# A change to a kernel

A Trainium2 kernel in raw Bass. Each change is traced through the code before it is run; then its result is given, and at the end why.

## The inputs

From the reference program:

~~~python
kernel_name = 'mk_decoder_preln_d1_seqx_r4_104d21'
~~~

The reference program's inputs, by name, type and shape:

~~~text
x: float32 [8, 512, 256]
ctx_1024: float32 [8, 512, 256]
mask_BxSxS2_ik1: int32 [8, 512, 512]
L0_attn_ln_g: float32 [256]
L0_attn_ln_b: float32 [256]
L0_attn_w_qkvb: float32 [256, 1024]
L0_attn_b_qkvb: float32 [1024]
L0_attn_w_out: float32 [256, 256]
L0_attn_b_out: float32 [256]
L0_xattn_gamma: float32 [256]
L0_xattn_beta: float32 [256]
L0_ffn_ln_g: float32 [256]
L0_ffn_ln_b: float32 [256]
L0_ffn_w1: float32 [1024, 256]
L0_ffn_w2: float32 [256, 1024]
~~~

## The kernel

This version passes the check below. Parts that the changes do not touch are left out, as marked.

~~~python
import math
from contextlib import ExitStack
import numpy as np
import concourse.bass as bass
from concourse import mybir
F32 = mybir.dt.float32
BF16 = mybir.dt.bfloat16
I32 = mybir.dt.int32
ALU = mybir.AluOpType
ACT = mybir.ActivationFunctionType
AX = mybir.AxisListType
P = 128
B, S, D = 8, 512, 256
NH, HD = 16, 16
NW = S // P
NT = B * NW
DC = D // P
FF = 1024
FC = FF // P
# ... lines 20 to 26 stand in the diff
LN_EPS = 1e-5
NORM_EPS = 1e-6
NEG = -9000000000000000.0
ROUND = 12582912.0
BITS = 31
BLOCK = (18, 17)
SAMPLES, SAMPLE, SAMPLE_EVERY = (5, 8), (48, 96), (48, 256)
# ... lines 34 to 41 left out
X_GROUPS = [(0, 2), (2, 8), (8, 14), (14, NCK)]
# ... lines 43 to 45 left out
ORDER = [(0, 0), (0, 1), (0, 2), (1, 0), (1, 1), (1, 2), (0, 3), (1, 3)] + [(b, w) for b in range(2, B) for w in range(NW)]
# ... lines 47 to 80 left out
    at = np.float32(1.0 - 0.005) * np.float32(n - 1)
# ... lines 82 to 84 left out
class Chain:
    def __init__(self, engine, sem):
        self.engine, self.sem, self.k = engine, sem, 0
    def issue(self, instruction):
        self.k += 1
        instruction.then_inc(self.sem, 1)
        return self.k
    def need(self, place):
        self.engine.wait_ge(self.sem, place)
    def __call__(self, instruction):
        self.need(self.issue(instruction))
    def restart(self):
        self.engine.sem_clear(self.sem)
        self.k = 0
def decoder(nc, x, ctx, mask, ln_g, ln_b, w_qkvb, b_qkvb, w_out, b_out, x_gamma, x_beta,
# ... lines 100 to 105 left out
    with ExitStack() as stack:
        def sb(name, shape, dt=F32):
            return stack.enter_context(nc.sbuf_tensor(name, shape, dt))
        def sem(name):
            return stack.enter_context(nc.semaphore(name))
# ... lines 111 to 132 left out
        columns = sb("columns", [P, 6 * DC])
# ... lines 134 to 141 left out
        at = [0]
# ... lines 143 to 150 left out
        after_loads = at[0]
        wraw = [arena[:, k * 2 * FF:(k + 1) * 2 * FF].rearrange("p (c n) -> p c n", c=(FC, DC)[k]) for k in range(2)]
        at[0] = after_loads
        cbuf = take(NH * 48)
        sq = take(CW)
# ... lines 156 to 161 stand in the diff
        prod = take(1024)
        PF = [PR[:, 0:1024], take(1024)]
        red = take(128)
        assert at[0] - third >= NW * (D + S)
        sexp_flat, kexp_flat, wq_flat = take(NH * P), take(NH // 2 * P), take(DC * 4 * D)
        sexp = sexp_flat.rearrange("p (h n) -> p h n", h=NH)
        kexp = kexp_flat.rearrange("p (b n) -> p b n", b=NH // 2)
# ... lines 169 to 174 left out
        for c0, m0 in ((third, third + NW * D), (betas_at, betas_at + 4 * CW + NH * P)):
# ... lines 176 to 185 left out
        at[0] = 0
# ... lines 187 to 194 left out
        at[0] = 0
        padded = take_work(9 * 2 * CW).rearrange("p (r z) -> p r z", z=2 * CW)
        kq = [padded[:, 2 * k + 1, :] for k in range(4)]
# ... lines 198 to 200 left out
        qe = take_work(2 * CW).rearrange("p (f e t) -> p f e t", f=DC, e=2)
        ust = take_work(2 * D).rearrange("p (e n) -> p e n", e=2)
# ... lines 203 to 206 left out
        at[0] = 0
# ... lines 208 to 238 left out
        two, two_g = a_few(2), a_few(2)
# ... lines 240 to 242 left out
        at[0] = 0
# ... lines 244 to 264 left out
        ps = [stack.enter_context(nc.psum_tensor(f"ps{k}", [P, 512], F32)) for k in range(4)]
# ... lines 266 to 272 left out
        (consts, dve, pool_own, tern_ready, tern_T, tern_out, abs_ready, abs_sum,
         stat_ready, biases_ready, factors_ready, rounded, bounded, x_sums) = [sem(n) for n in (
             "consts dve pool_own tern_ready tern_T tern_out abs_ready abs_sum "
             "stat_ready biases_ready factors_ready rounded bounded x_sums").split()]
        w_in, vec_in, vec_T, vec_ready, wo_in, wraw_in, const_in = (
            sem(n) for n in "w_in vec_in vec_T vec_ready wo_in wraw_in const_in".split())
        x_in = [sem(f"x_in{k}") for k in range(len(X_GROUPS))]
        xs_in = [sem(f"xs_in{k}") for k in range(4)]
        (u_done, ut_ready, far_used, pre2, prod1, prod2, sexp_dve, kt_ready, rn_ready, k_ready, c_ready, x_done) = [
            sem(n) for n in ("u_done ut_ready far_used pre2 prod1 prod2 sexp_dve kt_ready rn_ready k_ready c_ready "
                             "x_done").split()]
        (sexp_act, upd_out, ust_ready, kexp_ready, att_out, kraw_ready, oT_ready, dq_ready, beta_ready, nT_ready, qe_ready,
         xn_ready, xr_ready) = [sem(n) for n in (
             "sexp_act upd_out ust_ready kexp_ready att_out kraw_ready oT_ready dq_ready beta_ready nT_ready qe_ready "
             "xn_ready xr_ready").split()]
        (s_mm, uT_mm, g1_mm, g2_mm, ret_mm, rn_T, att_mm, k_mm, q_mm, beta_mm, n_mm, o_mm, w_mm, xn_T) = [
            sem(n) for n in ("s_mm uT_mm g1_mm g2_mm ret_mm rn_T att_mm k_mm q_mm beta_mm n_mm o_mm w_mm "
                             "xn_T").split()]
        att_masked, xb_ready, seeded, half_masked, pool_chain = (sem(n) for n in "att_masked xb_ready seeded half_masked pool_chain".split())
        ctx_in = [sem(f"ctx_in{k}") for k in range(4)]
        (ctx_T, ctxT_ready, q_ready, q_T, qT_ready, logit_mm, logit_ready, prob_ready,
         prob_T, probT_ready, pv_ready, y_ready) = [sem(n) for n in (
             "ctx_T ctxT_ready q_ready q_T qT_ready logit_mm logit_ready prob_ready "
             "prob_T probT_ready pv_ready y_ready").split()]
        (hq_ready, hq_T, hqT_ready, up_mm, act_own, gabs,
         gr_ready, gc_ready, ga_ready, gd_ready, down_mm, out_ready, stored) = [sem(n) for n in (
             "hq_ready hq_T hqT_ready up_mm act_own gabs "
             "gr_ready gc_ready ga_ready gd_ready down_mm out_ready stored").split()]
        yn_ready, hr_ready, hs_ready, tok_mm, picked, cand_ready = [sem(n) for n in "yn_ready hr_ready hs_ready tok_mm picked cand_ready".split()]
        mixed_out, key_copied = sem("mixed_out"), sem("key_copied")
        last_known, q_early, att_moments, hid_moments, last_moments, xbeta_late = [
            sem(n) for n in "last_known q_early att_moments hid_moments last_moments xbeta_late".split()]
        (means_known, squares_known, q_known, yn_known, hn_known, hn_ready, xbeta_ready, y_scaled, x2_ready, h_scaled,
         h_ready, h_last, habs_ready, cand_taken) = [sem(n) for n in (
             "means_known squares_known q_known yn_known hn_known hn_ready xbeta_ready y_scaled x2_ready h_scaled "
             "h_ready h_last habs_ready cand_taken").split()]
        found = sem("found")
        part = [sem(f"part{k}") for k in range(2)]
        whole = [sem(f"whole{k}") for k in range(2)]
        slow_part = [sem(f"slow_part{k}") for k in range(2)]
        slow_whole = [sem(f"slow_whole{k}") for k in range(2)]
        slow_own = [sem(f"slow_own{k}") for k in range(2)]
        scale_ready = [sem(f"scale_ready{k}") for k in range(2)]
# ... lines 316 to 319 left out
        def logit_bank(n):
            return (ps[1][:, :], psG[:, 512:1024], ps[0][:, :])[n % 3]
# ... lines 322 to 336 left out
        def load_x(engine, k, b):
            first, last = X_GROUPS[k]
            rows = x[b:b + 1, first * CT:last * CT, :].rearrange("a (n t) d -> t (a n) d", t=CT)
            engine.dma_start(xc[b * CT:(b + 1) * CT, first:last, :], rows).then_inc(x_in[k], 16)
        @block.sync
        def _(sp):
# ... lines 343 to 358 left out
            for j in range(NCK):
# ... lines 360 to 364 left out
                if j == NCK - 2:
                    sp.wait_ge(ret_mm, NCK)
                    for t, vec in ((xg_s, x_gamma), (xb_s, x_beta), (fg_s, f_g), (fb_s, f_b)):
                        sp.dma_start(t[:, :], everywhere(vec)).then_inc(const_in, 16)
                if j == NCK - 1:
                    sp.wait_ge(u_done, NCK)
                    context(2)
                sp.wait_ge(x_done, j + 1)
                for b in range(B):
                    sp.dma_start(xs[c * CT:(c + 1) * CT, w * B + b, :], xc[b * CT:(b + 1) * CT, j, :]).then_inc(xs_in[w], 16)
            sp.wait_ge(o_mm, NCK)
# ... lines 376 to 386 left out
        def _(pool):
# ... lines 388 to 390 left out
            G.memset(ones[:, :], 1.0).then_inc(consts, 1)
            pool.wait_ge(pool_own, 2)
            blocks = block16[:, :].rearrange("p (h i) -> p h i", h=NH // DC)
            G.affine_select(out=blocks, in_=blocks, compare_op=ALU.is_ge, fill=0.0, base=0,
                            pattern=[[-HD, NH // DC], [0, HD]], channel_multiplier=1).then_inc(pool_own, 1)
            pool.wait_ge(pool_own, 3)
            G.affine_select(out=blocks, in_=blocks, compare_op=ALU.is_ge, fill=0.0, base=HD - 1,
                            pattern=[[HD, NH // DC], [0, HD]], channel_multiplier=-1).then_inc(consts, 1)
            G.affine_select(out=ident[:, :], in_=ident[:, :], compare_op=ALU.not_equal, fill=1.0,
                            base=0, pattern=[[-1, P]], channel_multiplier=1).then_inc(consts, 1)
            pool.wait_ge(consts, 3)
            G.tensor_copy(ident_b[:, :], ident[:, :]).then_inc(consts, 1)
            G.memset(cbuf, 0.0).then_inc(consts, 1)
            for k in range(5):
                G.memset(padded[:, 2 * k, :], 0.0).then_inc(consts, 1)
            G.memset(kexp.rearrange("p b n -> p (b n)"), 0.0).then_inc(consts, 1)
            G.memset(sexp.rearrange("p h n -> p (h n)"), 0.0).then_inc(consts, 1)
            G.memset(ust.rearrange("p e n -> p (e n)"), 0.0).then_inc(consts, 1)
            G.memset(G3, 0.0).then_inc(consts, 1)
            pool.wait_ge(consts, 14)
# ... lines 411 to 425 stand in the diff
                ss, root, length = nrm
                own(G.tensor_scalar(length, ss, NORM_EPS * NORM_EPS, None, ALU.max))
                own(G.tensor_tensor(root, length, half, ALU.pow))
                pool.wait_ge(rn_T, m)
                G.tensor_copy(rn_wide.rearrange("p (h d) -> p h d", d=HD),
                              root.rearrange("p (h a) -> p h a", a=1).broadcast_to([P, NH, HD])).then_inc(rn_ready, 1)
            def x_added(j):
                pool.wait_ge(mixed_out, j + 1)
# ... lines 434 to 439 left out
            def row_norms(w):
                cols = slice(w * B, (w + 1) * B)
# ... lines 442 to 444 left out
                G.tensor_tensor(qs[:, cols], qs[:, cols], qr[:, cols], ALU.mult).then_inc(q_known, 1)
# ... lines 446 to 503 left out
            def roots(first, end, root, gain, floor, shift, ready):
# ... lines 505 to 507 left out
                G.tensor_tensor(shift[:, first:end], s1[:, first:end], root[:, first:end], ALU.mult).then_inc(ready, 1)
# ... lines 509 to 542 left out
        def _(act):
            A = nc.scalar
            def state(j):
                act.wait_ge(s_mm, j)
                for heads in (slice(0, NH // 2), slice(NH // 2, NH)):
                    for r in range(2, 4):
                        rows = slice(32 * r, 32 * r + 32)
                        for e in range(2):
                            cols = slice(32 * r + HD * e, 32 * r + HD * e + HD)
# ... lines 552 to 555 left out
            def updates_out(j):
                act.wait_ge(u_done, j + 1)
                act.wait_ge(uT_mm, j)
                A.activation(upd.rearrange("p (h t) -> p h t", t=CT),
                             cbuf.rearrange("p (h s) -> p h s", s=48)[:, :, 0:CT], ACT.Copy).then_inc(upd_out, 1)
            def updates_turned(j):
                act.wait_ge(uT_mm, j + 1)
                act.wait_ge(o_mm, j)
                for e in range(2):
                    last = A.activation(ust[:, e, :].rearrange("p (h e d) -> p e h d", e=2, d=HD)[:, e],
                                        update_bank(j)[:, 0:D].rearrange("p (h e d) -> p e h d", e=2, d=HD)[:, e], ACT.Copy)
                last.then_inc(ust_ready, 1)
            def keys_spread(j):
                act.wait_ge(kt_ready, j + 1)
                act.wait_ge(s_mm, j)
                for r in range(4):
                    rows = slice(32 * r, 32 * r + 32)
# ... lines 573 to 583 stand in the diff
                for f in range(DC):
                    A.activation(kq[m % 4][:, f * P:(f + 1) * P], ps[1][:, f * P:(f + 1) * P], ACT.Identity,
                                 bias=bcol[:, DC + f:DC + f + 1])
                    last = A.activation(sq[:, f * P:(f + 1) * P], ps[1][:, f * P:(f + 1) * P], ACT.Square,
                                        bias=bcol[:, DC + f:DC + f + 1])
                last.then_inc(kraw_ready, 1)
            def key_sums_out(m):
                act.wait_ge(n_mm, m + 1)
                act.wait_ge(rn_ready, m)
                A.activation(nrm[0], ps[1][:, 0:NH], ACT.Copy, scale=-1.0).then_inc(seeded, 1)
            def key_copied_out(m):
                act.wait_ge(k_ready, m + 1)
                A.activation(ps[1][:, CW:2 * CW], kq[m % 4][:, 0:CW], ACT.Copy).then_inc(key_copied, 1)
            def mixed_copied(j):
                act.wait_ge(w_mm, j + 1)
                act.wait_ge(x_done, j)
                A.activation(mixed_s, ps[2][:, 0:D], ACT.Copy).then_inc(mixed_out, 1)
            def outputs_turned(j):
                act.wait_ge(o_mm, j + 1)
                act.wait_ge(w_mm, j)
                A.activation(oT.rearrange("p (h t) -> p h t", t=CT),
                             psR[j % 2][:, :].rearrange("p (h k t) -> p h k t", k=2, t=CT)[:, :, 1], ACT.Copy, scale=-1.0).then_inc(oT_ready, 1)
            def queries(m):
                act.wait_ge(q_mm, m + 1)
                for f in range(DC):
                    last = A.activation(kq[m % 4][:, CW + f * P:CW + (f + 1) * P], ps[2][:, f * P:(f + 1) * P], ACT.Identity,
                                        bias=bcol[:, f:f + 1])
                last.then_inc(dq_ready, 1)
            def betas(m):
                act.wait_ge(beta_mm, m + 1)
                for f in range(DC):
                    last = A.activation(beta[m % 4][:, f * P:(f + 1) * P], ps[0][:, f * P:(f + 1) * P], ACT.Sigmoid,
                                        bias=bcol[:, 3 * DC + f:3 * DC + f + 1])
                last.then_inc(beta_ready, 1)
            def scaled_by_feature(m):
                act.wait_ge(xn_T, m + 1)
                for c in range(DC):
                    last = A.activation(nT[m % 4][:, c, :], ps[0][:, c * P:(c + 1) * P], ACT.Identity,
# ... lines 622 to 628 stand in the diff
                                        ACT.Copy, scale=nparity[:, e:e + 1])
                last.then_inc(qe_ready, 1)
            def normed_x(i):
                act.wait_ge(stat_ready, [a <= i < b for a, b in STAT_GROUPS].index(True) + 1)
                if i >= 2:
# ... lines 634 to 641 left out
            def input_sums(k):
                first = 8 + 3 * k
# ... lines 644 to 651 left out
            def input_squares(k):
                first = 8 + 3 * k
# ... lines 654 to 684 left out
            def weights_turned(q):
                act.wait_ge(tern_T, q + 1)
                if q < 2:
                    A.activation(w1t[:, q, :], ps[q][:, :].bitcast(BF16), ACT.Copy).then_inc(tern_out, 1)
                else:
                    A.activation(flat(w2t[:, 4 * (q - 2):4 * (q - 2) + 4, :]), psT[q - 2].bitcast(BF16), ACT.Copy).then_inc(tern_out, 1)
            def row_sums(i):
# ... lines 692 to 695 left out
                A.activation(scrap[i % 2], xs[:, i, :], ACT.Copy, accum_out=s1[:, i:i + 1]).then_inc(act_own, 1)
            def row_means(w):
                act.wait_ge(act_own, (w + 1) * B)
                A.activation(qs[:, w * B:(w + 1) * B], s1[:, w * B:(w + 1) * B], ACT.Copy, scale=-1.0 / D).then_inc(means_known, 1)
# ... lines 700 to 727 left out
            def context_whole(b, c):
                act.wait_ge(ctx_T, DC * b + c + 1)
                A.activation(ctxT[b][:, c, :], context_bank(b, c), ACT.Copy).then_inc(ctxT_ready, 1)
            def context_piece(b, p):
# ... lines 732 to 734 left out
                A.activation(ctxT[b % 2][:, p // 2, p % 2 * D:p % 2 * D + D], piece_bank, ACT.Copy).then_inc(ctxT_ready, 1)
# ... lines 736 to 753 left out
            def query_turned(n):
# ... lines 755 to 757 left out
                A.activation(flat(nT[n % 2][:, :, :]), query_bank(n), ACT.Copy, scale=-1.0 / math.sqrt(D)).then_inc(qT_ready, 1)
# ... lines 759 to 764 left out
            def probabilities_turned(n):
# ... lines 766 to 768 left out
                A.activation(probT[n % 2], ps[prob_bank(n)][:, :], ACT.Copy).then_inc(probT_ready, 1)
# ... lines 770 to 790 left out
            def exists(i):
                return 0 <= i < NCK
# ... lines 793 to 797 left out
            act.wait_ge(consts, 1)
# ... lines 799 to 817 left out
            act.wait_ge(consts, CONSTS)
            early_tiles = iter(range(2 * B))
            for j in range(NCK + 1):
# ... lines 821 to 835 left out
                if j >= 1 and exists(j + 2):
                    key_sums_out(j + 2)
                if j == NCK:
# ... lines 839 to 842 left out
                if exists(j):
                    early_work(j)
                    early_stats(j)
                    for _ in range(QUERIES_AT.get(j, 0)):
                        early_query(next(early_tiles))
                    attention_out(j, 0)
                    attention_out(j, 1)
                if exists(m + 2):
# ... lines 851 to 858 stand in the diff
                    queries(m)
                    if j == 0:
                        input_sums(0)
                    if j < MOMENT_SLOTS:
                        input_squares(j)
                    betas(m)
                    keys(m)
                if m == NCK:
                    act.wait_ge(squares_known, 3 * B)
                    A.activation(scrap[0][:, 0:1], ones[:, 0:1], ACT.Exp)
                if exists(j - 1):
                    mixed_copied(j - 1)
                if j == NCK - 1:
# ... lines 872 to 906 left out
            def quantised(i):
# ... lines 908 to 910 left out
                A.activation(hq[i % 2][:, :], absb[i % 2][:, :], ACT.Copy, bias=-ROUND).then_inc(hq_ready, 1)
            def turned(i):
# ... lines 913 to 915 left out
                A.activation(hqT[i % 2][:, :], psT[i % 2].bitcast(BF16), ACT.Copy).then_inc(hqT_ready, 1)
            def gelu(i, f):
                n = i * FC + f
                act.wait_ge(up_mm, n + 1)
                A.activation(gT[:, n * 512:(n + 1) * 512], ps[n % 3][:, :], ACT.Gelu, scale=deq[:, 0:1]).then_inc(gabs, 1)
# ... lines 921 to 953 left out
        def _(v):
# ... lines 955 to 1029 left out
            def solve(j, between):
# ... lines 1031 to 1034 left out
                for t in range(1, CT):
# ... lines 1036 to 1042 left out
                    elif t % 4 == 2:
                        a = t // 4
                        part = prod[:, 0:NH * 8].rearrange("p (h t s) -> p h t s", t=2, s=4)
# ... lines 1046 to 1054 left out
                    else:
                        n, a = (8, 0) if t == 8 else (4, t // 8)
                        src = far if n == 8 else g2h[:, :, a].rearrange("p h (t s) -> p h t s", s=4)
                        part = prod[:, 0:NH * n * n].rearrange("p (h t s) -> p h t s", t=n, s=n)
# ... lines 1059 to 1073 left out
            def keys_normed(m):
                v.wait_ge(rn_T, m + 1)
                if m >= 2:
                    v.wait_ge(kraw_ready, min(m + 2, NCK))
# ... lines 1078 to 1112 left out
            def far_products(m):
                v.wait_ge(k_ready, m + 1)
                if m >= 2:
                    v.wait_ge(g1_mm, 2 * (m - 1))
                    v.wait_ge(key_copied, m - 1)
# ... lines 1118 to 1120 left out
            def near_products(m):
                v.wait_ge(g2_mm, m)
                v.wait_ge(k_ready, m + 1)
                if m >= 2:
                    v.wait_ge(key_copied, m - 1)
# ... lines 1126 to 1131 left out
            def state(j):
                v.wait_ge(s_mm, j)
                v.wait_ge(ret_mm, j)
                for heads in (slice(0, NH // 2), slice(NH // 2, NH)):
                    for r in range(2):
                        rows = slice(32 * r, 32 * r + 32)
# ... lines 1138 to 1142 left out
            def keys_turned(m):
                v.wait_ge(kexp_ready, m)
                V.transpose(kt, kq[m % 4][:, 0:CW]).then_inc(kt_ready, 1)
# ... lines 1146 to 1215 left out
            def exists(i):
                return 0 <= i < NCK
# ... lines 1218 to 1227 left out
            V.tensor_copy(columns[:, :], ps[2][:, 0:6 * DC]).then_inc(vec_ready, 1)
            v.wait_ge(vec_ready, 1)
            v.wait_ge(consts, CONSTS)
# ... lines 1231 to 1339 left out
            def narrowed(k, n_cand, hi, lo):
                values, n_kept = cand[:, 0:n_cand], n_cand // KEPT * 8
                c_f = c_i[:, :].bitcast(F32)
                for s in range(SAMPLES[k]):
                    first = s * SAMPLE_EVERY[k]
                    done = own.issue(V.max(ranks[:, 8 * s:8 * s + 8], cand[:, first:first + SAMPLE[k]]))
                own.need(done)
                V.tensor_reduce(acc2[:, 0:1], ranks[:, 0:8 * SAMPLES[k]].rearrange("p (s e) -> p s e", e=8)[:, :, 7:8],
                                AX.XY, ALU.add).then_inc(part[k], 1)
# ... lines 1349 to 1360 left out
                for e in range(EDGES):
                    V.tensor_scalar(edge_marks[:, e * n_cand:(e + 1) * n_cand], values, edge[:, e:e + 1], None,
                                    ALU.is_ge, ALU.add, accum_out=counts[:, e:e + 1]).then_inc(part[k], 1)
# ... lines 1364 to 1383 left out
                for r in range(ROUNDS[k]):
# ... lines 1385 to 1387 left out
                    for e in range(3):
                        V.tensor_scalar(marks[e][:, 0:n_kept], kept_k, trial[r % 2][:, e:e + 1], None, ALU.is_ge, ALU.add,
                                        accum_out=shares[:, e:e + 1]).then_inc(part[k], 1)
# ... lines 1391 to 1419 left out
            def in_last_block(k, kept_k):
                n_kept = kept_k.shape[1]
                V.tensor_scalar(marks[0][:, 0:n_kept], kept_k, upper, None, ALU.is_ge, ALU.add,
                                accum_out=shares[:, 0:1]).then_inc(part[k], 1)
                own(V.scalar_tensor_tensor(cand2[:, 0:n_kept], kept_k, upper, kept_k, ALU.is_lt, ALU.mult))
                own(V.max(tops, cand2[:, 0:n_kept]))
                V.tensor_tensor(top2[:, 1:2], top2[:, 1:2], tops[:, 2:3], ALU.max).then_inc(part[k], 1)
# ... lines 1427 to 1432 left out
                V.tensor_reduce(row3[0:1, 0:2], at_place, AX.X, ALU.max).then_inc(part[k], 1)
# ... lines 1434 to 1436 left out
            def at_found(k, kept_k, hi, lo):
                n_kept = kept_k.shape[1]
                V.tensor_scalar(marks[0][:, 0:n_kept], kept_k, two[:, 0:1], None, ALU.is_ge, ALU.add,
                                accum_out=shares[:, 0:1]).then_inc(part[k], 1)
                own(V.scalar_tensor_tensor(cand2[:, 0:n_kept], kept_k, two[:, 0:1], kept_k, ALU.is_lt, ALU.mult))
                V.tensor_reduce(tops[:, 0:1], cand2[:, 0:n_kept], AX.X, ALU.max).then_inc(part[k], 1)
                v.wait_ge(whole[k], 3 + ROUNDS[k])
                own.issue(V.tensor_scalar(keep_i, psX[:, 3 * P:3 * P + 1], float(hi - lo), wanted, ALU.add, ALU.is_ge))
                V.tensor_reduce(row3[0:1, 0:2], psX[0:1, 0:2 * P].rearrange("p (a n) -> p a n", a=2), AX.X,
                                ALU.max).then_inc(part[k], 1)
# ... lines 1447 to 1454 left out
            def quantile(k, src, per_part, n_cand, negative_reach):
# ... lines 1456 to 1462 left out
                V.scalar_tensor_tensor(flag2[:, k:k + 1], lowv[:, :], negative_reach, flag[:, k:k + 1],
                                       ALU.is_le, ALU.max).then_inc(part[k], 1)
                v.wait_ge(part[k], EDGES + 3 * ROUNDS[k] + 5)
# ... lines 1466 to 1544 left out
        def _(pe):
            M = nc.tensor
            def ternary_sums():
                pe.wait_ge(abs_ready, 8)
                pe.wait_ge(far_used, 12)
                M.matmul(psG[:, 896:904], ones[:, :], wabs[:, :], start=True, stop=True).then_inc(abs_sum, 1)
            def weights_turned(q):
                if q == 0:
                    pe.wait_ge(tern_ready, 8)
                for r in range(8):
                    if q < 2:
                        bank, block = ps[q][:, :], w1q[:, r, q * P:(q + 1) * P]
                    else:
                        bank, block = psT[q - 2], w2q[:, r % 2, (4 * (q - 2) + r // 2) * P:(4 * (q - 2) + r // 2 + 1) * P]
                    last = M.transpose(bank.bitcast(BF16)[:, r * P:(r + 1) * P], block, ident_b[:, :])
                last.then_inc(tern_T, 1)
            def state(j):
                pe.wait_ge(kexp_ready, j + 1)
                for b in range(NH // 2):
                    if b % 4 == 0:
                        pe.wait_ge(ut_ready, 2 * j + 1 + b // 4)
                    last = M.matmul(psS[:, b * 64:b * 64 + 64], kexp[:, b, :], utm[:, b * 64:b * 64 + 64],
                                    start=j == 0 and b == 0, stop=True, skip_group_check=True)
# ... lines 1568 to 1574 stand in the diff
                last.then_inc(uT_mm, 1)
            def near_gram(m):
                pe.wait_ge(prod2, m + 1)
                if m >= 1:
                    pe.wait_ge(far_used, m)
                M.matmul(psG[:, 0:512], block16[:, :], PR[:, 1024:1536], start=True, stop=True)
                M.matmul(psG[:, 512:896], block16[:, :], PR[:, 1536:1920], start=True, stop=True).then_inc(g2_mm, 1)
            def far_gram(m, f):
                pe.wait_ge(prod1, m + 1)
                pe.wait_ge(pre2, m + 1)
                M.matmul(psG[:, f * 512:(f + 1) * 512], block16[:, :], PF[m % 2][:, f * 512:(f + 1) * 512],
                         start=True, stop=True).then_inc(g1_mm, 1)
            def retrieval(m):
                pe.wait_ge(k_ready, m + 1)
                pe.wait_ge(dq_ready, m + 1)
                first = 2 * (m % 4)
                rows = padded[:, first:first + 3, :].rearrange("p z (k h t) -> p h z k t", k=2, t=CT)
                into = psR[m % 2][:, :].rearrange("p (h k t) -> p h k t", k=2, t=CT)
                for h in range(NH):
                    if h % (NH // 2) == 0:
                        pe.wait_ge(sexp_dve, 2 * m - 1 + h // (NH // 2))
                        pe.wait_ge(sexp_act, 2 * m - 1 + h // (NH // 2))
                    a, b = 1 if h == 0 else 0, 2 if h == NH - 1 else 3
                    last = M.matmul(into[:, h - 1 + a:h - 1 + b], sexp[:, h, :], rows[:, h, a:b],
                                    start=False, stop=True, skip_group_check=True)
                last.then_inc(ret_mm, 1)
            def norms_turned(m):
                pe.wait_ge(rn_ready, m + 1)
                pe.wait_ge(k_ready, m)
                if m == 14:
                    pe.wait_ge(factors_ready, 1)
# ... lines 1606 to 1623 stand in the diff
                    first = s * D + f * P
                    for c in range(DC):
                        last = M.matmul(out[:, f * P:(f + 1) * P], wq_s[:, c, first:first + P], nT[m % 4][:, c, :],
                                        start=c == 0, stop=c == DC - 1)
                last.then_inc(sem, 1)
            def queries(m):
                pe.wait_ge(dq_ready, m)
                pe.wait_ge(nT_ready, m + 1)
                project(ps[2], m, 0, q_mm)
            def betas(m):
                project(ps[0], m, 3, beta_mm)
            def keys(m):
                pe.wait_ge(seeded, m)
                project(ps[1], m, 1, k_mm)
            def values(m):
                into = psR[m % 2][:, :].rearrange("p (f b k t) -> p f k b t", f=DC, k=2, t=CT)
                for f in range(DC):
                    first = 2 * D + f * P
                    for c in range(DC):
                        last = M.matmul(into[:, f, 0], wq_s[:, c, first:first + P], nT[m % 4][:, c, :].rearrange("p (b t) -> p b t", t=CT),
                                        start=f == 0 and c == 0, stop=c == DC - 1, skip_group_check=True)
                if m == 0:
                    last.then_inc(ret_mm, 1)
            def key_sums(m):
                pe.wait_ge(kraw_ready, m + 1)
                pick = block16[:, :].rearrange("p (h d) -> p h d", d=HD)[:, :, 0]
                for f in range(DC):
                    last = M.matmul(ps[1][:, f * B:(f + 1) * B], sq[:, f * P:(f + 1) * P], pick, start=True, stop=True)
                last.then_inc(n_mm, 1)
            def outputs(j):
                pe.wait_ge(ust_ready, j + 1)
                pe.wait_ge(att_masked, j + 1)
# ... lines 1656 to 1673 stand in the diff
                    last = M.matmul(ps[2][:, 0:D], oT[:, c * P:(c + 1) * P], wo_s[:, c, :], start=c == 0, stop=c == DC - 1)
                last.then_inc(w_mm, 1)
            def turn(m):
                pe.wait_ge(xn_ready, m + 1)
                pe.wait_ge(beta_ready, m)
                for c in range(DC):
                    last = M.transpose(ps[0][:, c * P:(c + 1) * P], xn[m % 2][:, c * P:(c + 1) * P], ident[:, :])
                last.then_inc(xn_T, 1)
            def context_whole(b, c):
                pe.wait_ge(ctx_in[b], 32)
                if b == 0:
                    pe.wait_ge(far_used, NCK)
                else:
                    pe.wait_ge(mixed_out, NCK - 1)
                for u in range(NW):
                    last = M.transpose(context_bank(b, c)[:, u * P:(u + 1) * P], ctx_s[b][:, u, c * P:(c + 1) * P], ident[:, :])
# ... lines 1690 to 1697 left out
            def query(n):
                if n in EARLY:
                    pe.wait_ge(q_early, len(EARLY))
                    rows = y[:, ORDER[n][1] * B + ORDER[n][0], :]
                else:
                    k = LATE.index(n)
                    pe.wait_ge(q_ready, k + 1)
                    rows = xn[k % 2][:, :]
# ... lines 1706 to 1710 left out
            def logits(n):
# ... lines 1712 to 1714 left out
                if n == 0:
                    pe.wait_ge(k_ready, NCK)
                elif n == 2:
                    pe.wait_ge(ust_ready, NCK)
# ... lines 1719 to 1723 left out
            def probabilities(n):
                pe.wait_ge(prob_ready, n + 1)
                if n == 1:
                    pe.wait_ge(mixed_out, NCK)
# ... lines 1728 to 1744 left out
            def exists(i):
                return 0 <= i < NCK
            pe.wait_ge(consts, 1)
            for _ in range(30):
                M.matmul(psX[:, 0:P], ones[:, :], ones[:, :], start=True, stop=True)
            pe.wait_ge(consts, 4)
            pe.wait_ge(vec_in, 48)
            M.transpose(ps[2][:, 0:6 * DC], vector_rows, ident[0:6 * DC, 0:6 * DC]).then_inc(vec_T, 1)
# ... lines 1753 to 1773 left out
            pe.wait_ge(consts, CONSTS)
            pe.wait_ge(wo_in, 32)
            for j in range(NCK + 1):
# ... lines 1777 to 1782 left out
                if j >= 2 and exists(j):
# ... lines 1784 to 1786 left out
                if exists(j - 1):
                    updates_turned(j - 1)
                if j >= 1 and exists(j):
                    retrieval(j)
                if j >= 1 and exists(j + 2):
                    pe.wait_ge(prod2, j + 2)
                    key_sums(j + 2)
                if j == NCK:
                    logits(1)
                    query(2)
                    context_whole(1, 0)
                    context_whole(1, 1)
                    pe.wait_ge(ctxT_ready, 4)
                if exists(j):
                    far_gram(j, 0)
                    far_gram(j, 1)
                    attention(j, 0)
# ... lines 1804 to 1829 stand in the diff
                    if j == 0:
                        values(1)
                    keys(m)
                if exists(j - 1):
                    mixed(j - 1, m)
                if j == NCK - 1:
# ... lines 1836 to 1855 left out
            def combine(part_s, whole_s):
                with pe.Fori(0, BITS + 1) as r:
                    pe.wait_ge(part_s, r + 1)
                    M.matmul(psX[:, 0:1], ones[:, :], acc2[:, 0:1], start=True, stop=True).then_inc(whole_s, 1)
# ... lines 1860 to 1864 left out
                M.matmul(psX[:, 0:2], ones[0:1, :], row2b[0:1, :], start=True, stop=True).then_inc(whole_s, 1)
            def quantile(k):
                pe.wait_ge(part[k], 1)
                M.matmul(psX[:, 0:1], ones[:, :], acc2[:, 0:1], start=True, stop=True).then_inc(whole[k], 1)
                pe.wait_ge(part[k], 1 + EDGES)
                M.matmul(psX[:, 0:EDGES], ones[:, :], counts, start=True, stop=True).then_inc(whole[k], 1)
                for r in range(ROUNDS[k]):
                    pe.wait_ge(part[k], 4 + EDGES + 3 * r)
                    M.matmul(psX[:, 0:3], ones_b, shares[:, 0:3], start=True, stop=True).then_inc(whole[k], 1)
                pe.wait_ge(part[k], 3 + EDGES + 3 * ROUNDS[k])
# ... lines 1875 to 1880 left out
                pe.wait_ge(part[k], 4 + EDGES + 3 * ROUNDS[k])
                M.matmul(psX[:, 0:len(columns)], ones[0:1, :], row3[0:1, 0:len(columns)], start=True, stop=True).then_inc(whole[k], 1)
                pe.wait_ge(part[k], EDGES + 3 * ROUNDS[k] + 5)
# ... lines 1884 to 1907 left out
            def up_by_token(i, f):
# ... lines 1909 to 1911 left out
                for c in range(DC):
                    first = c * 512 + r * P
# ... lines 1914 to 1931 left out
            for n in range(NT):
# ... lines 1933 to 1937 left out
                for f in range(FC):
                    first = f * 512 + r * P
# ... lines 1940 to 1957 left out
~~~

## The check

Each version is built for the chip and then run in the instruction-level simulator with its race detector on. The run must end, and the outputs must be finite and agree with the reference within bounds. A version can fail by a data race, a semaphore race, a deadlock, NaN or inf, wrong values, a read of memory that it has not written, or a refusal by the build. The simulator fills memory that was never written with NaN and refuses most reads of bytes that still belong to an earlier tile. The race detector takes semaphore waits and drains, with what follows from them, as order. Queue order serves between TensorE's matmuls and transposes, except in the row-tile case below; on another engine it does not order a compute instruction's write after an earlier compute instruction's read, whatever the distance. It also counts as data races, when nothing orders them, two engines on one PSUM bank and 32-partition quadrant, reads included; two matmuls from different row tiles of one tiling mode into one bank and quadrant; and two Pool instructions in which different Q7 cores both read or both write the same 16 partitions, the cores being counted from each operand's start partition. A wait on an engine's compute instruction covers its earlier compute instructions. Most reads of SBUF or PSUM bytes last written under another tensor's name are refused, padding included.

## Change 1, to the kernel above

~~~diff
--- before.py
+++ after.py
@@ -20,7 +20,8 @@
 CT = 16
 NCK = S // CT
 CW = NH * CT
-CONSTS = 16
+HALF = P // 2
+CONSTS = 17
 SEED = float(0x5F3759DF)
 SEG = 128
 H_SEG = 256
@@ -156,6 +157,8 @@
         betas_at = at[0]
         beta = [take(CW) for _ in range(4)]
         attn = [take(NH * P) for _ in range(2)]
+        same_half = attn[0][:, NH * HALF:NH * HALF + HALF]
+        all_pairs = attn[1][:, NH * HALF:NH * HALF + P]
         PR = take(1920)
         third = at[0]
         G2, G3, G4 = take(512), take(512), take(128)
@@ -411,15 +414,25 @@
             g3 = G3.rearrange("p (q t s) -> p q t s", t=2, s=4)
             for t in range(2):
                 G.memset(g3[:, :, t, 2 + t], 1.0).then_inc(consts, 1)
+            G.memset(all_pairs, 1.0).then_inc(half_masked, 1)
+            pool.wait_ge(half_masked, 1)
+            G.affine_select(out=all_pairs, in_=all_pairs, compare_op=ALU.is_ge, fill=0.0, base=0,
+                            pattern=[[1, P]], channel_multiplier=-1).then_inc(half_masked, 1)
+            pool.wait_ge(half_masked, 2)
+            blocks = all_pairs.rearrange("p (b t) -> p b t", t=CT)
+            G.affine_select(out=blocks, in_=blocks, compare_op=ALU.is_ge, fill=0.0, base=0,
+                            pattern=[[-CT, B], [0, CT]], channel_multiplier=1).then_inc(half_masked, 1)
+            pool.wait_ge(half_masked, 3)
+            for u in range(2):
+                rows = slice(HALF * u, HALF * u + HALF)
+                G.tensor_copy(same_half[rows, :], all_pairs[rows, HALF * u:HALF * u + HALF]).then_inc(half_masked, 1)
+            pool.wait_ge(half_masked, 5)
+            G.memset(all_pairs, 0.0).then_inc(consts, 1)
             def mask_attention(j):
-                pool.wait_ge(att_out, 4 * (j + 1))
-                keys = attn[j % 2].rearrange("p (h t) -> p h t", h=NH)
-                G.affine_select(out=keys, in_=keys, compare_op=ALU.is_ge, fill=0.0, base=0,
-                                pattern=[[0, NH], [1, P]], channel_multiplier=-1).then_inc(half_masked, 1)
-                pool.wait_ge(half_masked, j + 1)
-                pairs = attn[j % 2].rearrange("p (h b t) -> p h b t", h=NH, t=CT)
-                G.affine_select(out=pairs, in_=pairs, compare_op=ALU.is_ge, fill=0.0, base=0,
-                                pattern=[[0, NH], [-CT, B], [0, CT]], channel_multiplier=1).then_inc(att_masked, 1)
+                pool.wait_ge(att_out, 2 * (j + 1))
+                keys = attn[j % 2][:, 0:NH * HALF].rearrange("p (h t) -> p h t", h=NH)
+                G.tensor_tensor(keys, keys, same_half.rearrange("p (a t) -> p a t", a=1).broadcast_to([P, NH, HALF]),
+                                ALU.mult).then_inc(att_masked, 1)
             own = Chain(pool, pool_chain)
             def key_norms(m):
                 pool.wait_ge(seeded, m + 1)
@@ -573,11 +586,11 @@
                     last = A.activation(kexp[rows, :, 32 * r:32 * r + 32],
                                         kt[rows, :].rearrange("p (b n) -> p b n", n=32), ACT.Copy)
                 last.then_inc(kexp_ready, 1)
-            def attention_out(j, r):
-                act.wait_ge(att_mm, 4 * j + r + 1)
-                if r == 0 and j >= 1:
+            def attention_out(j, f):
+                act.wait_ge(att_mm, 2 * j + f + 1)
+                if f == 0 and j >= 1:
                     act.wait_ge(o_mm, j - 1)
-                A.activation(attn[j % 2][:, r * 512:(r + 1) * 512], ps[(2, 0)[r % 2]][:, :], ACT.Copy).then_inc(att_out, 1)
+                A.activation(attn[j % 2][:, f * 512:(f + 1) * 512], ps[(2, 0)[f]][:, :], ACT.Copy).then_inc(att_out, 1)
             def keys(m):
                 act.wait_ge(k_mm, m + 1)
                 act.wait_ge(n_mm, m)
@@ -622,7 +635,7 @@
                                         bias=lnb_s[:, c:c + 1], scale=lng_s[:, c:c + 1])
                 last.then_inc(nT_ready, 1)
             def queries_by_parity(j):
-                act.wait_ge(att_mm, 4 * j)
+                act.wait_ge(att_mm, 2 * j)
                 act.wait_ge(dq_ready, j + 1)
                 for e in range(2):
                     last = A.activation(qe[:, :, e, :], kq[j % 4][:, CW:2 * CW].rearrange("p (f t) -> p f t", f=DC),
@@ -851,8 +864,6 @@
                     normed_x(m + 2)
                 if exists(j):
                     residual(j)
-                    attention_out(j, 2)
-                    attention_out(j, 3)
                 if exists(j - 1):
                     outputs_turned(j - 1)
                 if exists(m):
@@ -1568,7 +1579,7 @@
                 last.then_inc(s_mm, 1)
             def updates_turned(j):
                 pe.wait_ge(upd_out, j + 1)
-                pe.wait_ge(att_out, 4 * (j + 1))
+                pe.wait_ge(att_out, 2 * (j + 1))
                 pe.wait_ge(mixed_out, j)
                 for f in range(DC):
                     last = M.transpose(update_bank(j)[:, f * P:(f + 1) * P], upd[:, f * P:(f + 1) * P], ident[:, :])
@@ -1606,18 +1617,19 @@
                 for f in range(DC):
                     last = M.transpose(turned_norms_bank(m)[:, f * P:(f + 1) * P], rn_wide[:, f * P:(f + 1) * P], ident[:, :])
                 last.then_inc(rn_T, 1)
-            def attention(j, r):
-                if r == 0:
+            def attention(j, f):
+                if f == 0:
                     pe.wait_ge(qe_ready, j + 1)
                     pe.wait_ge(ust_ready, j)
-                elif r == 1:
+                else:
                     pe.wait_ge(nT_ready, min(j + 4, NCK))
-                else:
-                    pe.wait_ge(att_out, 4 * j + r - 1)
-                rows = slice(32 * r, 32 * r + 32)
-                for f in range(DC):
-                    last = M.matmul(ps[(2, 0)[r % 2]][:, f * 2 * P:(f + 1) * 2 * P], kq[j % 4][rows, f * P:(f + 1) * P],
-                                    qe[rows, f].rearrange("p e t -> p (e t)"), start=True, stop=True)
+                for u in range(2):
+                    tokens = slice(HALF * u, HALF * u + HALF)
+                    for r in range(4):
+                        rows = slice(32 * r, 32 * r + 32)
+                        last = M.matmul(ps[(2, 0)[f]][tokens, r * P:(r + 1) * P].rearrange("p (e t) -> p e t", e=2),
+                                        kq[j % 4][rows, f * P + HALF * u:f * P + HALF * u + HALF],
+                                        qe[rows, f, :, tokens], start=True, stop=True)
                 last.then_inc(att_mm, 1)
             def project(out, m, s, sem):
                 for f in range(DC):
@@ -1656,18 +1668,20 @@
                 into = psR[j % 2][:, :].rearrange("p (f b k t) -> p f k b t", f=DC, k=2, t=CT)
                 for f in range(DC):
                     for e in range(2):
-                        for r in range(4):
-                            at_ = r * 512 + (2 * f + e) * P
-                            cols = slice(f * P + 32 * r, f * P + 32 * r + 32)
-                            last = M.matmul(into[32 * r:32 * r + 32, f, 1], ust[:, e, cols],
-                                            attn[j % 2][:, at_:at_ + P].rearrange("p (b t) -> p b t", t=CT),
-                                            start=False, stop=True, skip_group_check=True)
+                        for u in range(2):
+                            rows = slice(HALF * u, HALF * u + HALF)
+                            for r in range(4):
+                                at_ = f * 512 + r * P + e * HALF
+                                cols = slice(f * P + 32 * r, f * P + 32 * r + 32)
+                                last = M.matmul(into[32 * r:32 * r + 32, f, 1, 4 * u:4 * u + 4], ust[rows, e, cols],
+                                                attn[j % 2][rows, at_:at_ + HALF].rearrange("p (b t) -> p b t", t=CT),
+                                                start=False, stop=True, skip_group_check=True)
                 last.then_inc(o_mm, 1)
             def mixed(j, m):
                 if m < NCK:
                     pe.wait_ge(dq_ready, m + 1)
                 else:
-                    pe.wait_ge(att_out, min(4 * (j + 2), 4 * NCK))
+                    pe.wait_ge(att_out, min(2 * (j + 2), 2 * NCK))
                 pe.wait_ge(oT_ready, j + 1)
                 pe.wait_ge(mixed_out, j)
                 for c in range(DC):
@@ -1804,26 +1818,23 @@
                     attention(j, 1)
                 if exists(j - 1):
                     outputs(j - 1)
-                if exists(j):
-                    attention(j, 2)
-                    attention(j, 3)
                 if exists(j + 2) and j >= 1:
                     norms_turned(j + 2)
                 if exists(m):
-                    pe.wait_ge(att_out, 4 * j + 3)
+                    pe.wait_ge(att_out, 2 * j + 1)
                     queries(m)
                     if j == 0:
                         norms_turned(2)
-                    pe.wait_ge(att_out, 4 * j + 4)
+                    pe.wait_ge(att_out, 2 * j + 2)
                 elif exists(j + 1):
-                    pe.wait_ge(att_out, 4 * j + 3)
+                    pe.wait_ge(att_out, 2 * j + 1)
                     kept_busy(ps[2], 4)
                 if j == 11:
                     ternary_sums()
                 if exists(j + 1):
                     near_gram(j + 1)
                 if j < NCK <= m:
-                    pe.wait_ge(att_out, 4 * j + 4)
+                    pe.wait_ge(att_out, 2 * j + 2)
                     kept_busy(ps[0], 7)
                 if exists(m):
                     betas(m)
~~~

### Trace

1. The diff, hunk by hunk.
- Constants: adds `HALF = 64`; `CONSTS` goes from 16 to 17.
- Arena: new views `same_half = attn[0][:, 1024:1088]` and `all_pairs = attn[1][:, 1024:1152]`.
- Pool setup: builds the mask once in `all_pairs`, copies it to `same_half`, puts five increments on `half_masked` and one more on `consts`. `mask_attention` becomes one `tensor_tensor` on columns 0:1024 and waits `att_out >= 2*(j+1)`.
- ScalarE `attention_out`: waits `att_mm >= 2j+f+1`, reads `ps[2]` for f=0 and `ps[0]` for f=1.
- ScalarE `queries_by_parity`: waits `att_mm >= 2j`.
- ScalarE loop: drops `attention_out(j, 2)` and `(j, 3)`.
- TensorE `updates_turned`: waits `att_out >= 2*(j+1)`.
- TensorE `attention(j, f)`: eight matmuls (u in 0..1, r in 0..3) into one bank per call; the `att_out` wait for r=2,3 goes.
- TensorE `outputs`: the contraction is split into two 64-partition halves u.
- TensorE `mixed`: `att_out` count halved.
- TensorE loop: drops `attention(j, 2)` and `(j, 3)`; four `att_out` waits rescaled.

2. The `consts` count. The printed lines have Pool waiting `consts >= 14`, then two `g3` memsets bring it to 16, the old `CONSTS`. The new `G.memset(all_pairs, 0.0).then_inc(consts, 1)` makes 17, equal to the new `CONSTS`. ScalarE, VectorE and TensorE each wait `consts >= CONSTS`, and that value is reached only when all 17 increments have landed.

3. The Pool mask build. `half_masked` runs 1 (memset), 2 (first select), 3 (second select), 5 (two copies). Each step waits for the value before it. The wait for 5 needs both copies, and no wait asks for 4, so no wait can be met by different increments. `mask_attention` no longer uses this semaphore.
The first select keeps column n >= p. The second keeps p - 16b >= 0. Together they keep same-block pairs with n >= p, as the old two selects did per head.

4. The two copies as Pool neighbours. With u=0, `same_half[0:64]` comes from `all_pairs[0:64, 0:64]`. With u=1, `same_half[64:128]` comes from `all_pairs[64:128, 64:128]`. No wait stands between them. Do different Q7 cores touch the same 16 partitions? Counted from each operand's start, cores 0..3 serve partitions 0..63 in the first copy and 64..127 in the second, so the partition sets are disjoint.
Against the full-width select before, the wait for 3 orders them. Against the memset after, the wait for 5 does. Against the later full-width read of `same_half` in `mask_attention`, the wait for 5 precedes it on the same queue. Whether anything else uses these arena bytes earlier lies in lines left out.

5. Survival of `same_half`. `attention_out` now writes `attn[j % 2][:, 0:512]` and `[:, 512:1024]`. `mask_attention` writes 0:1024. In `outputs` the largest `at_` is 512 + 384 + 64 = 960, ending at 1024. Columns 1024:1088 are outside all three printed ranges.

6. Semaphore counts in the loop. `att_mm` and `att_out` each gain 2 per j.
- j=0: `attention_out(0, 0)` waits 1, `(0, 1)` waits 2; `mask_attention(0)` waits `att_out >= 2`.
- j=15: waits 31 and 32; mask waits 32.
- j=31: waits 63 and 64; mask waits 64 = 2*NCK, the cap in `mixed`.
`pe.wait_ge(att_out, 2j+1)` covers the copy out of `ps[2]` before `queries(m)` rewrites it. `2j+2` covers `ps[0]` before `betas(m)`. The removed wait `att_out >= 4j+r-1` guarded the second use of each bank within one j, and that second use is gone. The counts are consistent and show no cycle.

7. Shapes in the new `attention`. For f=0, u=0, r=0: lhsT is `kq[0:32, 0:64]`, so K=32 and M=64. rhs is `qe[0:32, 0, :, 0:64]`, 2 x 64 = 128 columns. The output is `ps[2][0:64, 0:128]`. For r=1 the operands start at partition 32 and the output is `ps[2][0:64, 128:256]`. r=2 starts at 64 with columns 256:384, and r=3 at 96 with columns 384:512. Operand starts are 0/32/64/96 and output starts are 0 and 64, all legal tile positions.

8. Row tiles against banks in `attention`. The Trainium skill, "TensorE: Matmul & The Clock Gate", states that the row of the tile position comes from where lhsT and rhs start in SBUF, and that matmuls on distinct row groups run concurrently.
In the old code `rows` was fixed per call. Both matmuls of a call used one row tile. r=0 and r=1 went to different banks, and r=2 and r=3 re-entered a bank only after `pe.wait_ge(att_out, 4*j + r - 1)`, which followed from the earlier row tile's completion.
In the new code the loop `for r in range(4)` sits inside one call. Four matmuls of the same 32 x 64 shape, from row tiles 0, 32, 64 and 96, write `ps[2]` on partitions 0..63 (quadrants 0 and 1). Does anything order r=0 before r=1? The loop body holds only the matmul; the single `then_inc(att_mm, 1)` is on the last, and there is no wait or drain between them.
Do disjoint columns save it? The Trainium skill, "PSUM — Partial Sum Buffer", states that different row tiles cannot access one bank at once, that software must synchronise them, and that two TensorE writes from different row tiles of one tiling mode into one bank and quadrant raise the collision error. The check takes no queue order across row tiles and counts this pair as a data race. It stands in `attention(0, 0)` at r=0 and r=1, and in every later call.

9. The new `outputs`. For fixed f and e, u=0 uses operands from partition 0 and u=1 from partition 64: two row tiles of a 64 x 32 mode. Both write `into[32r:32r+32, f, 1, ...]`, the same quadrant r. The columns are f*256 + b*32 + 16 + t, with b in 0..3 or 4..7, so both lie within 256 fp32 columns of one bank. No wait separates u=0 from u=1. This is a second race of the same kind. `outputs(0)` is issued on trip j=1, after `attention(0, 0)`.

10. Values. PSUM column r*128 + e*64 + t lands in `attn` at f*512 + r*128 + e*64 + t, which matches `at_`. The mask index 0..15 over 64-wide groups matches `same_half`. Pairs across halves were masked to zero before, so dropping them changes no sum. The `start=True` matmuls in `attention` clear bits only and nothing accumulates there. The arithmetic is unchanged.

11. Weighing. Counts, mask and indices hold, and no printed operand breaks a hardware rule. Two faults are certain on every schedule, since the race detector judges by order and not by timing: the four row tiles into one bank and quadrant in `attention`, and the two row tiles in `outputs`. The first is met on trip j=0 in `attention(0, 0)`. The forecast is a data race, reported as a PSUM bank conflict between matmuls r=0 and r=1 on `ps[2]`.

Verdict before the run: it fails with a data race (chance of passing: 4 in 100).

### Result

The version failed with a data race.

~~~text
PsumBankConflict: PSUM bank conflict (core 0): PE WRITE(ps2) and the earlier PE WRITE(ps2) both use PSUM bank 2, partitions 0-31, and nothing orders them: the earlier instruction is PE instruction #94 and engine PE is only synchronized with PE instructions through #91. PSUM collision: two Tensor Engine matmuls from different row tiles (stationary operands at SBUF partitions 0 and 32, tiling mode 32x64) write the same PSUM bank quadrant (partitions 0-63 and 0-63) without ordering. The PE array runs different row tiles of one tiling mode concurrently; on trn2 this is NRT error 1004 (PSUM_COLLISION) at 4 or more fp32 columns per matmul and silently wrong sums at 1-2 columns.
Prior Instruction I-9858 :  PE Matmult wait:S[ust_ready]>=0 out=[dt.float32@ps2_set:[[512, 64], [1, 128]]] in=[dt.float32@work_set+5888:[[7900, 32], [128, 2], [1, 64]], dt.float32@work_set+512:[[7900, 32], [1, 64]]] start_tensor_calc=True stop_tensor_calc=True tile_size=(32, 64) tile_position=(0, 0) 
Current Instruction I-9859 :  PE Matmult out=[dt.float32@ps2_set+128:[[512, 64], [1, 128]]] in=[dt.float32@work_set+258688:[[7900, 32], [128, 2], [1, 64]], dt.float32@work_set+253312:[[7900, 32], [1, 64]]] start_tensor_calc=True stop_tensor_calc=True tile_size=(32, 64) tile_position=(32, 0) 
~~~

## Trying a fix

Step 8 found it: #94 and the write before it are `attention(0, 0)` at r=0 and r=1, mode 32x64, partitions 0 and 32, bank `ps2`, synchronized only through #91. Completion waits on TensorE must separate these row tiles, and the two 64-row tiles in `outputs`.

~~~diff
--- before.py
+++ after.py
@@ -303,5 +303,5 @@
              "gr_ready gc_ready ga_ready gd_ready down_mm out_ready stored").split()]
         yn_ready, hr_ready, hs_ready, tok_mm, picked, cand_ready = [sem(n) for n in "yn_ready hr_ready hs_ready tok_mm picked cand_ready".split()]
-        mixed_out, key_copied = sem("mixed_out"), sem("key_copied")
+        mixed_out, key_copied, tile_done = sem("mixed_out"), sem("key_copied"), sem("tile_done")
         last_known, q_early, att_moments, hid_moments, last_moments, xbeta_late = [
             sem(n) for n in "last_known q_early att_moments hid_moments last_moments xbeta_late".split()]
@@ -1556,4 +1556,5 @@
         def _(pe):
             M = nc.tensor
+            tile_end = Chain(pe, tile_done)
             def ternary_sums():
                 pe.wait_ge(abs_ready, 8)
@@ -1624,11 +1625,13 @@
                 else:
                     pe.wait_ge(nT_ready, min(j + 4, NCK))
-                for u in range(2):
-                    tokens = slice(HALF * u, HALF * u + HALF)
-                    for r in range(4):
-                        rows = slice(32 * r, 32 * r + 32)
+                for r in range(4):
+                    rows = slice(32 * r, 32 * r + 32)
+                    for u in range(2):
+                        tokens = slice(HALF * u, HALF * u + HALF)
                         last = M.matmul(ps[(2, 0)[f]][tokens, r * P:(r + 1) * P].rearrange("p (e t) -> p e t", e=2),
                                         kq[j % 4][rows, f * P + HALF * u:f * P + HALF * u + HALF],
                                         qe[rows, f, :, tokens], start=True, stop=True)
+                    if r < 3:
+                        tile_end(last)
                 last.then_inc(att_mm, 1)
             def project(out, m, s, sem):
@@ -1667,8 +1670,10 @@
                 pe.wait_ge(att_masked, j + 1)
                 into = psR[j % 2][:, :].rearrange("p (f b k t) -> p f k b t", f=DC, k=2, t=CT)
-                for f in range(DC):
-                    for e in range(2):
-                        for u in range(2):
-                            rows = slice(HALF * u, HALF * u + HALF)
+                for u in range(2):
+                    if u == 1:
+                        tile_end(last)
+                    rows = slice(HALF * u, HALF * u + HALF)
+                    for f in range(DC):
+                        for e in range(2):
                             for r in range(4):
                                 at_ = f * 512 + r * P + e * HALF
~~~

Each row tile in `attention` now completes before the next starts, and all u=0 matmuls of `outputs` complete before u=1. `att_mm` and `o_mm` keep their counts. `tile_done` gains 6 per `attention` pair and 1 per `outputs`, 224 in all, used only by TensorE, so no cycle arises. The e=0, e=1 accumulation order stays. The risks are one more semaphore and faults hidden until now, likely around arena bytes allocated in left-out lines. Chance of passing: 78 in 100.

The patched version passed the check.

The pass confirms the patched version in the simulator; it was not run on a chip. The fault is cured, at the cost of row-tile overlap within a call. The `outputs` hunk was not tested alone. "#94 and the write before it" is wrong: #94 is the earlier write. "Each row tile" holds within a call: `if r < 3` puts no `tile_done` wait after r=3, so the next call, which writes the other bank, need not wait for it. The arena risk was a guess at left-out lines.

## Why change 1 failed

The Trainium skill, "PSUM — Partial Sum Buffer", decides it: different row tiles of one tiling mode may not write one bank and quadrant unsynchronised, disjoint columns or not. Before the change, each `attention` call used one row tile and the `att_out` wait guarded a bank's second use; `outputs` contracted over all 128 partitions at once. A chip would be harmed: at 128 columns the message gives error 1004 when the writes collide (not run).

The trace in hindsight. The forecast was right, and step 8 decided it: it holds on the bank, the row tiles, the mode and the missing wait. Step 9's race in `outputs` was never reached by the failing run; the patched version orders that pair with `tile_done`, so its pass does not test the step, which rests on the printed loop and the rule. Steps 4 and 5 rested partly on left-out lines (whether the arena bytes have other users); the pass of the patched version, which keeps the mask build, settles that doubt for the simulator. Step 11's claim that `attention(0, 0)` is met first assumed the left-out head of the TensorE loop; the wait `ust_ready>=0` on I-9858 confirms j=0.

To carry over. When matmul loops are re-nested so that the operands' start partition varies inside one call, list for each PSUM bank and quadrant the row tiles that write it. Two row tiles of one tiling mode must not write one bank and quadrant without a completion wait or a drain between them, even on disjoint columns; separate banks remove the need.
